# A change to a kernel

A Trainium2 kernel in raw Bass. Each change is traced through the code before it is run; then its result is given, and at the end why.

## The inputs

From the reference program:

~~~python
kernel_name = 'mk_audio_tower_d1_tok_audfeat512_r4_7a560d'
~~~

The reference program's inputs, by name, type and shape:

~~~text
x: float32 [8, 750, 128]
L0_tok_W: float32 [128, 640]
L0_tok_b: float32 [128]
L0_tok_gamma: float32 [128]
L0_tok_beta: float32 [128]
L0_attn_Wq: float32 [128, 128]
L0_attn_bq: float32 [128]
L0_attn_Wk: float32 [128, 128]
L0_attn_bk: float32 [128]
L0_ffn_pos_w: float32 [128, 1, 3]
L0_ffn_pos_b: float32 [128]
L0_ffn_qkv_w: float32 [384, 128]
L0_ffn_qkv_b: float32 [384]
L0_ffn_wo_w: float32 [128, 128]
L0_ffn_wo_b: float32 [128]
~~~

## The kernel

This version passes the check below. Parts that the changes do not touch are left out, as marked.

~~~python
from contextlib import ExitStack
import concourse.bass as bass
from concourse import mybir
P = 128
F32 = mybir.dt.float32
BF16 = mybir.dt.bfloat16
# ... lines 7 to 19 stand in the diff
FIRST, LAST_PERIOD = 8, 56
def audio_tower_kernel(nc: bass.Bass, x, tok_W, tok_b, tok_gamma, tok_beta, attn_Wq, attn_bq, attn_Wk, attn_bk,
                       pos_w, pos_b, qkv_w, qkv_b, wo_w, wo_b, out):
    B, T, C = x.shape
    TAPS = tok_W.shape[1] // C
    N = T - TAPS + 1
    H2 = N // 2
    NT = -(-N // P)
    NP = NT * P
    LAST = N - (NT - 1) * P
    XR = T // NT
    HEADS = 8
    D = C // HEADS
    DA = D + 1
    SCALE = float(C) ** -0.5
    EPS = 1e-5
    WEIGHT_LOADS = 16
# ... lines 37 to 43 stand in the diff
    def end_no(b, name):
        before = 0 if isinstance(b, int) and b == B - 1 else NF
        return (NF + NE) * (b + 1) - NE + before + END_NO[name]
    with ExitStack() as ctx:
        def sb(name, shape, dt=F32):
            return ctx.enter_context(nc.sbuf_tensor(name, shape, dt))
        def sem(name):
# ... lines 51 to 59 stand in the diff
        Wk_sb = sb("Wk_sb", [P, P])
        qkv_rows = sb("qkv_rows", [P, 3, P])
        qkv_cols = sb("qkv_cols", [P, 3, P])
        wo_rows = sb("wo_rows", [P, P])
        wo_cols = sb("wo_cols", [P, P])
        vec = sb("vec", [P, 6])
        qkvb = sb("qkvb", [P, 2, 1])
        posw = sb("posw", [P, 3])
        vb_row = sb("vb_row", [P, C])
        wob_row = sb("wob_row", [P, C])
        bq_s = sb("bq_s", [P, 1])
        q2b_s = sb("q2b_s", [P, 1])
        posw1 = sb("posw1", [P, 1])
# ... lines 73 to 76 left out
        hT = sb("hT", [P, B, NP])
        stats = sb("stats", [P, B, 2, 6])
# ... lines 79 to 81 left out
        bn_scale = sb("bn_scale", [P, 1])
        bn_tmp = sb("bn_tmp", [P, 1])
        bn_bias = sb("bn_bias", [P, 1])
        hb = sb("hb", [P, NP])
        h1 = sb("h1", [P, NT, P])
        h2 = sb("h2", [P, NT, P])
# ... lines 88 to 92 left out
        xn = sb("xn", [P, NT, P])
        xnT = sb("xnT", [P, NP])
        qT = sb("qT", [P, NP])
        kT = sb("kT", [P, N])
        att_sc = sb("att_sc", [P, N])
        neg_max = sb("neg_max", [P, 1])
        prob = sb("prob", [P, NP])
# ... lines 100 to 103 left out
        yn = sb("yn", [P, NT, P])
        yT = sb("yT", [P, NP + 1])
        y2a = sb("y2a", [P, N])
        y2b = sb("y2b", [P, N])
        y2T = sb("y2T", [P, NP])
        qf = sb("qf", [P, 2, N])
        rem = sb("rem", [P, 2, N])
        parts = sb("parts", [P, 2, 3, NP], BF16)
        v_rows = sb("v_rows", [P, NT, P])
        v_aug = sb("v_aug", [P, NT, HEADS, DA])
        stack = sb("stack", [P, 2, 2, NP], BF16)
        v_head = sb("v_head", [P, 2, NT, DA])
# ... lines 116 to 122 stand in the diff
        o_inv = sb("o_inv", [P, NT, HEADS])
        o_n = sb("o_n", [P, NT, HEADS, D])
        oT = sb("oT", [P, NP])
        proj = sb("proj", [P, NT, P])
        res = sb("res", [P, NT, P])
        s_w = sem("weights_loaded")
        s_xin = [sem(f"x_loaded{u}") for u in range(2)]
        s_mem = sem("memsets_done")
        s_id0 = sem("ident_zeroed")
        s_id = sem("ident_ready")
        s_wt = sem("weight_transposes")
# ... lines 134 to 144 left out
        s_drain = sem("job_copied_out")
        s_hb = sem("h_normalised")
# ... lines 147 to 151 left out
        s_xn = sem("xn_ready")
        s_yn = sem("yn_ready")
        s_nmax = sem("attn_max")
        s_prob = sem("attn_probs")
        s_rinv = sem("attn_inverse")
        s_h2 = sem("h2_tiles")
        s_resid = sem("residual_with_bias")
        s_y2a = sem("pos_conv_step1")
        s_y2b = sem("pos_conv_step2")
        s_y2 = sem("y2T_ready")
        s_p1 = sem("qk_part1")
# ... lines 163 to 168 stand in the diff
        s_vh = sem("v_head_ready")
        s_sc = sem("scores_ready")
        s_ta = sem("top_a_found")
# ... lines 172 to 177 stand in the diff
        s_pv = sem("head_output")
        s_o = sem("o_raw_ready")
        s_oinv = sem("o_inverse")
        s_on = sem("o_normalised")
        s_res = sem("result_ready")
        s_out = sem("result_stored")
        def halves(ap):
            return ap.rearrange("p (h n) -> p h n", h=2)
        def copied(eng, number):
            eng.wait_ge(s_drain, number + 1)
        def periods(eng_period, eng):
            for j in range(FIRST, TPB):
                eng_period(-1, j, front=0)
            for j in range(FIRST):
                eng_period(0, j, front=None)
            with eng.Fori(0, B - 1) as b:
                for j in range(FIRST, LAST_PERIOD):
                    eng_period(b, j, front=b + 1)
            for j in range(FIRST, LAST_PERIOD):
                eng_period(B - 1, j, front=None)
        def begun(b):
            return not (isinstance(b, int) and b < 0)
        def steps(b, j, lag):
            i = j - lag
# ... lines 202 to 207 stand in the diff
        @block.sync
        def _(sp):
            for dst, src in (
                (W_rows[:], tok_W.rearrange("o (c f) -> o c f", c=TAPS)),
                (Wq_sb[:], attn_Wq), (Wk_sb[:], attn_Wk),
                (qkv_rows[:], qkv_w.rearrange("(j o) i -> o j i", j=3)),
                (wo_rows[:], wo_w),
                (posw[:], pos_w.rearrange("c a k -> c (a k)")),
                (vb_row[:], qkv_b[2 * C:3 * C].partition_broadcast(P)),
                (wob_row[:], wo_b.partition_broadcast(P)),
            ):
                sp.dma_start(dst, src).then_inc(s_w, 16)
            for j in range(2):
                sp.dma_start(qkvb[:, j, :], qkv_b[C * j:C * (j + 1)].rearrange("(p a) -> p a", a=1)).then_inc(s_w, 16)
            for i, v in enumerate((tok_b, tok_gamma, tok_beta, attn_bq, attn_bk, pos_b)):
                sp.dma_start(vec[:, i:i + 1], v.rearrange("(p a) -> p a", a=1)).then_inc(s_w, 16)
            for u in range(2):
                sp.dma_start(x_sb[0:XR, u], x[u].rearrange("(t p) f -> p t f", p=XR)).then_inc(s_xin[u], 16)
            with sp.Fori(1, B // 2) as p:
                for u in range(2):
# ... lines 228 to 274 stand in the diff
            nc.gpsimd.memset(qT[:, N:NP], 0.0).then_inc(s_mem, 1)
            nc.gpsimd.memset(prob[:, N:NP], 0.0).then_inc(s_mem, 1)
            nc.gpsimd.memset(yT[:, 0:1], 0.0).then_inc(s_mem, 1)
            nc.gpsimd.memset(y2T[:, N:NP], 0.0).then_inc(s_mem, 1)
            nc.gpsimd.memset(parts[:, :, :, N:NP], 0.0).then_inc(s_mem, 1)
            nc.gpsimd.memset(pen[:, :, N:NP], 1.0).then_inc(s_mem, 1)
            nc.gpsimd.memset(v_aug[:, :, :, D:DA], 1.0).then_inc(s_mem, 1)
            pool.wait_ge(s_mem, 11)
            nc.gpsimd.affine_select(out=real[:], in_=real[:], compare_op=ALU.is_ge, fill=0.0, base=N - 1,
                                    pattern=[[-P, NT]], channel_multiplier=-1).then_inc(s_mem, 1)
            pool.wait_ge(s_w, 16 * WEIGHT_LOADS)
            nc.gpsimd.tensor_scalar(bq_s[:], vec[:, 3:4], SCALE, None, ALU.mult).then_inc(s_small, 1)
            nc.gpsimd.tensor_scalar(q2b_s[:], qkvb[:, 0, :], SCALE, None, ALU.mult).then_inc(s_small, 1)
            nc.gpsimd.tensor_scalar(posw1[:], posw[:, 1:2], 1.0, None, ALU.add).then_inc(s_small, 1)
            pool.wait_ge(s_bagg, 2)
            nc.gpsimd.tensor_tensor(tok_rstd[:], tok_ve[:], neg_half[:, 0:1], ALU.pow).then_inc(s_bpow, 1)
# ... lines 291 to 297 stand in the diff
                        pool.wait_ge(s_lve, 2 * fb + ln + 1)
# ... lines 299 to 317 stand in the diff
                        pool.wait_ge(s_rem, 2 * fb + w + 1)
# ... lines 319 to 326 stand in the diff
                                                vb_row[:].rearrange("p (h d) -> p h d", d=D), ALU.add).then_inc(s_v, 1)
            def period(b, j, front):
                i, n = steps(b, j, 1)
                if i is not None:
                    s = i % 2
                    if i % NT == 0:
                        u = (i // NT) % 2
                        if i % TPB == 0:
                            pool.wait_ge(s_v, NT * (b + i // TPB + 1))
                        if not (isinstance(b, int) and b == 0 and i < 2 * NT):
                            pool.wait_ge(s_pv, n - NT)
                        apart(nc.gpsimd.tensor_copy(v_head[:, u, :, :], v_aug[:, :, (i // NT) % HEADS, :])
# ... lines 339 to 347 stand in the diff
                    copied(pool, end_no(b, "out1"))
                    pool.wait_ge(s_out, 32 * b + 16)
                    for f in range(2):
                        nc.gpsimd.tensor_tensor(res[:, 3 * f:3 * f + 3, :].rearrange("p t c -> p (t c)"),
                                                proj[:, 3 * f:3 * f + 3, :].rearrange("p t c -> p (t c)"),
                                                hT[:, b, 3 * P * f:3 * P * (f + 1)], ALU.add).then_inc(s_res, 1)
            periods(period, pool)
        @block.tensor
        def _(pe):
            def mm(o, l, r, start=True, stop=True):
                return nc.tensor.matmul(o, lhsT=l, rhs=r, start=start, stop=stop, skip_group_check=True)
            pe.wait_ge(s_w, 16 * WEIGHT_LOADS)
            pe.wait_ge(s_id, 3)
            for c in range(TAPS):
                last = nc.tensor.transpose(pair[0][:, c // 3, P * (c % 3):P * (c % 3 + 1)], W_rows[:, c, :], ident[:])
            last.then_inc(s_wt, 1)
            for j in range(3):
                nc.tensor.transpose(pair[1][:, 0, P * j:P * (j + 1)], qkv_rows[:, j, :], ident[:])
            nc.tensor.transpose(pair[1][:, 1, 0:P], wo_rows[:], ident[:]).then_inc(s_wt, 1)
            pe.wait_ge(s_wc, 4)
            def tok(p, first):
                for u in range(2):
# ... lines 370 to 372 left out
                    for t in range(NT):
                        last = nc.tensor.transpose(pair[u][:, t // 3, XR * (t % 3):XR * (t % 3 + 1)],
                                                   x_sb[0:XR, u, t, :], ident[0:XR, 0:XR])
                    last.then_inc(s_xps, 1)
                for u in range(2):
                    pe.wait_ge(s_xT, 2 * p + u + 1)
                    if not first:
                        pe.wait_ge(s_h, 2 * p + u - 1)
                    for f in range(2):
                        for c in range(TAPS):
                            last = mm(pair[2 + u][:, f, 0:H2], W_cols[:, c, :], xT[:, u, H2 * f + c:H2 * f + c + H2],
                                      c == 0, c == TAPS - 1)
                    last.then_inc(s_conv, 1)
            tok(0, True)
            with pe.Fori(1, B // 2) as p:
# ... lines 388 to 396 stand in the diff
            HALF = (range(0, 4), range(4, NT))
            def job(b, j, slot, front):
                if front is not None and (j, slot) in FRONT:
                    name, fb = FRONT[j, slot], front
                    number = front_no(fb, name)
                elif begun(b) and (j, slot) in END:
                    name, fb = END[j, slot], b
# ... lines 404 to 421 stand in the diff
                    last = mm(bank[:, 0:H2], Wk_sb[:], xnT[:, tokens])
                elif kind == "S":
# ... lines 424 to 436 stand in the diff
                elif kind == "v":
                    for n, k in enumerate(HALF[half]):
# ... lines 439 to 445 stand in the diff
                last.then_inc(s_full, 1)
            def period(b, j, front):
                i, n = steps(b, j, 0)
# ... lines 449 to 488 stand in the diff
                    last.then_inc(s_pv, 1)
            periods(period, pe)
        @block.scalar
        def _(act):
            act.wait_ge(s_wt, 2)
            nc.scalar.activation(W_cols[:, 0:3, :], pair[0][:, 0, 0:3 * P], ACT.Copy).then_inc(s_wc, 1)
            nc.scalar.activation(W_cols[:, 3:TAPS, :], pair[0][:, 1, 0:(TAPS - 3) * P], ACT.Copy).then_inc(s_wc, 1)
            nc.scalar.activation(qkv_cols[:], pair[1][:, 0, 0:3 * P], ACT.Copy).then_inc(s_wc, 1)
            nc.scalar.activation(wo_cols[:], pair[1][:, 1, 0:P], ACT.Copy).then_inc(s_wc, 1)
            def tok(p, first):
                for u in range(2):
                    act.wait_ge(s_xps, 2 * p + u + 1)
                    if not first:
                        act.wait_ge(s_conv, 2 * p + u - 1)
                    nc.scalar.activation(halves(xT[:, u, :]), pair[u][:, :, 0:T // 2], ACT.Copy).then_inc(s_xT, 1)
                for u in range(2):
                    act.wait_ge(s_conv, 2 * p + u + 1)
                    nc.scalar.activation(halves(hT[:, 2 * p + u, 0:N]), pair[2 + u][:, :, 0:H2], ACT.Relu,
                                         bias=vec[:, 0:1]).then_inc(s_h, 1)
            tok(0, True)
            with act.Fori(1, B // 2) as p:
# ... lines 510 to 518 stand in the diff
                    number = front_no(fb, name)
                elif begun(b) and (j, slot) in END:
                    name, fb = END[j, slot], b
                    number = end_no(b, name)
# ... lines 523 to 528 stand in the diff
                tokens = slice(H2 * half, H2 * (half + 1))
                tiles = slice(4 * half, min(4 * half + 4, NT))
                width = P * (4, 2)[half]
                at = 4 * P * half
                wide, product = bank[:, 0:width], bank[:, 0:H2]
                if kind == "h_rows":
                    ins = nc.scalar.activation(h1[:, tiles, :], wide, ACT.Copy)
                elif kind == "xn_cols":
                    ins = nc.scalar.activation(xnT[:, at:at + width], wide, ACT.Copy)
                elif kind == "q":
                    ins = nc.scalar.activation(qT[:, tokens], product, ACT.Identity, bias=bq_s[:], scale=SCALE)
# ... lines 540 to 545 stand in the diff
                elif kind == "A":
                    act.wait_ge(s_rinv, NT * fb + t + 1)
                    if not (isinstance(fb, int) and t == 0):
                        act.wait_ge(s_h2, NT * fb + t)
                    ins = nc.scalar.activation(att[:], bank[:, 0:P], ACT.Copy, scale=row_inv[:])
# ... lines 551 to 558 stand in the diff
                elif kind == "o_cols":
                    ins = nc.scalar.activation(oT[:, at:at + width], wide, ACT.Copy)
                elif kind == "out":
# ... lines 562 to 567 stand in the diff
                    act.wait_ge(s_tb, n + 1)
                    if not (isinstance(b, int) and b == 0 and i < 2):
                        act.wait_ge(s_st, n - 1)
                    nc.scalar.activation(halves(pen[:, s, 0:N]), pair[s][:, :, 0:H2], ACT.Relu,
                                         bias=top_b[:, s, 7:8], scale=-1.0).then_inc(s_pen, 1)
                i, n = steps(b, j, 3)
                if i is not None:
                    act.wait_ge(s_st, n + 1)
                    if not (isinstance(b, int) and b == 0 and i < 2):
# ... lines 577 to 600 stand in the diff
                    for f in range(2):
                        nc.vector.bn_stats(stats[:, 2 * p + u, f, :], hT[:, 2 * p + u, H2 * f:H2 * (f + 1)]
                                           ).then_inc(s_bst, 1)
            dve.wait_ge(s_bst, 2 * B)
            nc.vector.bn_aggr(tok_mv[:], stats[:].rearrange("p b f s -> p (b f s)")).then_inc(s_bagg, 1)
            dve.wait_ge(s_bagg, 1)
            nc.vector.tensor_scalar(tok_ve[:], tok_mv[:, 1:2], EPS, None, ALU.add).then_inc(s_bagg, 1)
            dve.wait_ge(s_bpow, 1)
            dve.wait_ge(s_w, 16 * WEIGHT_LOADS)
            nc.vector.tensor_tensor(bn_scale[:], tok_rstd[:], vec[:, 1:2], ALU.mult).then_inc(s_bagg, 1)
            dve.wait_ge(s_bagg, 3)
            nc.vector.tensor_tensor(bn_tmp[:], tok_mv[:, 0:1], bn_scale[:], ALU.mult).then_inc(s_bagg, 1)
            dve.wait_ge(s_bagg, 4)
            nc.vector.tensor_tensor(bn_bias[:], vec[:, 2:3], bn_tmp[:], ALU.subtract).then_inc(s_bn, 1)
            dve.wait_ge(s_small, 3)
# ... lines 616 to 628 stand in the diff
                    for t in mv_at.get(at, ()):
                        dve.wait_ge(s_lst, NT * (2 * fb + ln) + t + 1)
                        apart(nc.vector.bn_aggr(ln_mv[:, t, :], ln_stats[:, t, :])).then_inc(s_lmv, 1)
                    if j == out_at:
                        if slot == "a":
                            dve.wait_ge(s_lmv, NT * (2 * fb + ln + 1))
                            dve.wait_ge(s_lrs, 2 * fb + ln + 1)
                        for t in range(3 * (slot == "b"), 3 * (slot == "b") + 3):
                            last = nc.vector.tensor_scalar(dst[:, t, :], src[:, t, :], ln_mv[:, t, 0:1],
# ... lines 638 to 672 stand in the diff
                started = not (isinstance(b, int) and b == 0 and i is not None and i < 2)
                if i is not None:
                    s = i % 2
                    scores = pair[s][:, :, 0:H2]
                    dve.wait_ge(s_sc, n + 1)
                    if started:
                        dve.wait_ge(s_shift, n - 1)
                    apart(nc.vector.max(top_a[:, s, :], scores)).then_inc(s_ta, 1)
                if front is not None:
                    front_ops(j, "a", front)
                if begun(b) and j == 52:
                    dve.wait_ge(s_o, (b + 1) * TPB)
                    nc.vector.reciprocal(o_inv[:].rearrange("p t h -> p (t h)"),
                                         o_raw[:, b].rearrange("p t (h d) -> p (t h) d", d=DA)[:, :, D]
                                         ).then_inc(s_oinv, 1)
                if i is not None:
                    dve.wait_ge(s_ta, n + 1)
                    apart(nc.vector.match_replace(rest[:], top_a[:, s, :], scores, -3.0e38)).then_inc(s_rest, 1)
                if front is not None:
                    front_ops(j, "b", front)
                if begun(b) and j == 52:
                    dve.wait_ge(s_oinv, b + 1)
                    nc.vector.tensor_tensor(o_n[:].rearrange("p t h d -> p (t h) d"),
                                            o_raw[:, b].rearrange("p t (h d) -> p (t h) d", d=DA)[:, :, 0:D],
                                            o_inv[:].rearrange("p t h -> p (t h)").unsqueeze(2).broadcast_to(
                                                [P, NT * HEADS, D]), ALU.mult).then_inc(s_on, 1)
                if i is not None:
# ... lines 700 to 702 left out
                    apart(nc.vector.max(top_b[:, s, :], rest[:])).then_inc(s_tb, 1)
# ... lines 704 to 707 left out
def kernel(**inputs):
# ... lines 709 to 714 left out
    for name in _INS:
        a = _np.ascontiguousarray(inputs[name])
        arrays[f"in_{name}_dram"] = a
        args.append(nc.dram_tensor(f"in_{name}_dram", a.shape, _mybir.dt.from_np(a.dtype), kind="ExternalInput").ap())
    for i, (shape, dtype) in enumerate(_OUTS):
        dt = _mybir.dt.from_np(_np.dtype(dtype))
        args.append(nc.dram_tensor(f"out_{i}_dram", shape, dt, kind="ExternalOutput").ap())
    audio_tower_kernel(nc, *args)
    r = _run(nc, [arrays], core_ids=[0])
    got = tuple(r.results[0][f"out_{i}_dram"] for i in range(len(_OUTS)))
    return got[0]
~~~

## The check

Each version is built for the chip and then run in the instruction-level simulator with its race detector on. The run must end, and the outputs must be finite and agree with the reference within bounds. A version can fail by a data race, a semaphore race, a deadlock, NaN or inf, wrong values, a read of memory that it has not written, or a refusal by the build. The simulator fills memory that was never written with NaN and refuses most reads of bytes that still belong to an earlier tile.

## Change 1, to the kernel above

~~~diff
--- before.py
+++ after.py
@@ -7,13 +7,17 @@
 ALU = mybir.AluOpType
 ACT = mybir.ActivationFunctionType
 AX = mybir.AxisListType
-FRONT = {(9, "F"): "h_rows0", (9, "G"): "h_rows1", (13, "F"): "xn_cols0", (13, "G"): "xn_cols1",
-         (14, "F"): "q0", (14, "G"): "q1", (15, "F"): "k0", (15, "G"): "k1"}
+S_AT = (15, 18, 21, 24, 27, 30)
+P_AT = tuple(j + 4 for j in S_AT)
+A_AT = tuple(j + 5 for j in S_AT)
+FRONT = {(8, "G"): "h_rows0", (9, "F"): "h_rows1", (12, "F"): "xn_cols0", (12, "G"): "xn_cols1",
+         (13, "F"): "q0", (13, "G"): "q1", (14, "F"): "k0", (14, "G"): "k1"}
 for _t in range(6):
-    FRONT |= {(16 + 3 * _t, "F"): f"S0.{_t}", (16 + 3 * _t, "G"): f"S1.{_t}",
-              (18 + 3 * _t, "F"): f"P0.{_t}", (18 + 3 * _t, "G"): f"P1.{_t}", (20 + 3 * _t, "F"): f"A0.{_t}"}
-FRONT |= {(39, "F"): "y_cols0", (39, "G"): "y_cols1", (41, "G"): "qh0", (42, "F"): "qh1", (42, "G"): "kh0",
-          (43, "F"): "kh1", (43, "G"): "v0", (44, "F"): "v1"}
+    FRONT |= {(S_AT[_t], "F"): f"S0.{_t}", (S_AT[_t], "G"): f"S1.{_t}",
+              (P_AT[_t], "F"): f"P0.{_t}", (P_AT[_t], "G"): f"P1.{_t}", (A_AT[_t], "F"): f"A0.{_t}"}
+Y_AT = A_AT[-1] + 1
+FRONT |= {(Y_AT + 2, "F"): "y_cols0", (Y_AT + 2, "G"): "y_cols1", (Y_AT + 4, "F"): "qh0", (Y_AT + 4, "G"): "qh1",
+          (Y_AT + 5, "F"): "kh0", (Y_AT + 5, "G"): "kh1", (Y_AT + 6, "F"): "v0", (Y_AT + 6, "G"): "v1"}
 END = {(53, "F"): "o_cols0", (53, "G"): "o_cols1", (54, "F"): "out0", (54, "G"): "out1"}
 FRONT_NO = {name: n for n, (_, name) in enumerate(sorted(FRONT.items()))}
 END_NO = {name: n for n, (_, name) in enumerate(sorted(END.items()))}
@@ -37,7 +41,10 @@
     TPB = HEADS * NT
     BIG = float(2.0 ** 80)
     assert N == 2 * H2 and XR * NT == T and C == P and H2 <= 512 and NT == 6 and B % 2 == 0
+    PAIRS = ((0, 0), (0, 1), (0, 2), (1, 0), (1, 1), (2, 0))
+    RQ = len(PAIRS) * D
     NF, NE = len(FRONT), len(END)
+    qk_parts = nc.dram_tensor("qk_parts", [B, 2, 3, C, NP], BF16, kind="Internal").ap()
     def front_no(fb, name):
         n = FRONT_NO[name]
         return n if isinstance(fb, int) and fb == 0 else (NF + NE) * fb - NE + n
@@ -51,9 +58,8 @@
             return ctx.enter_context(nc.semaphore(name))
         pair = [ctx.enter_context(nc.psum_tensor(f"pair{i}", [P, 2, 512], F32)) for i in range(4)]
         ident = sb("ident", [P, P])
-        neg_ident = sb("neg_ident", [P, P], BF16)
+        ident_bf = sb("ident_bf", [P, P], BF16)
         neg_big = sb("neg_big", [P, P], BF16)
-        ones_bf = sb("ones_bf", [P, P], BF16)
         W_rows = sb("W_rows", [P, TAPS, P])
         W_cols = sb("W_cols", [P, TAPS, P])
         Wq_sb = sb("Wq_sb", [P, P])
@@ -116,7 +122,7 @@
         top_a = sb("top_a", [P, 2, 8])
         top_b = sb("top_b", [P, 2, 8])
         rest = sb("rest", [P, 2, H2])
-        shift = sb("shift", [P, 2, P], BF16)
+        shift = sb("shift", [P, 2, RQ + 1], BF16)
         pen = sb("pen", [P, 2, NP], BF16)
         wT = sb("wT", [P, 2, 2, 3 * P])
         o_raw = sb("o_raw", [P, B, NT, HEADS * DA])
@@ -163,6 +169,7 @@
         s_rem = sem("qk_remainder")
         s_p2 = sem("qk_part2")
         s_p3 = sem("qk_part3")
+        s_stored = sem("parts_in_dram")
         s_seen = sem("parts_seen")
         s_v = sem("values_ready")
         s_stack = [sem(f"stack{u}_loaded") for u in range(2)]
@@ -172,6 +179,9 @@
         s_rest = sem("rest_ready")
         s_tb = sem("top_b_found")
         s_shift = sem("shift_ready")
+        s_ones = sem("row_of_ones")
+        s_row = sem("shift_row")
+        s_rowc = sem("shift_row_in_stack")
         s_pen = sem("penalty_ready")
         s_st = sem("masked_scoresT")
         s_wT = sem("weightsT_ready")
@@ -202,6 +212,10 @@
             if isinstance(b, int) and (b < 0 or (b == 0 and i < 0) or (b == B - 1 and i >= TPB)):
                 return None, None
             return i, b * TPB + i
+        def job_bank(front, number):
+            if isinstance(front, int):
+                return pair[number // 2 % 2][:, number % 2, :], 4
+            return pair[3][:, 0, :], 1
         def apart(ins):
             return ins.wait_op(s_id0, 2, "sem-ge")
         block = ctx.enter_context(nc.Block())
@@ -228,47 +242,64 @@
                     sp.wait_ge(s_xps, 2 * p + u - 1)
                     sp.dma_start(x_sb[0:XR, u], x[2 * p + u].rearrange("(t p) f -> p t f", p=XR)
                                  ).then_inc(s_xin[u], 16)
+            def store_parts(fb):
+                for w in range(2):
+                    sp.wait_ge(s_p1, 4 * fb + 2 * w + 2)
+                    sp.dma_start(qk_parts[fb, w, 0], parts[:, w, 0, :]).then_inc(s_stored, 16)
+                for w in range(2):
+                    sp.wait_ge(s_p2, 2 * fb + w + 1)
+                    sp.dma_start(qk_parts[fb, w, 1], parts[:, w, 1, :]).then_inc(s_stored, 16)
+                for w in range(2):
+                    sp.wait_ge(s_p3, 2 * fb + w + 1)
+                    sp.dma_start(qk_parts[fb, w, 2], parts[:, w, 2, :]).then_inc(s_stored, 16)
             def load_stack(b, h):
                 u, fb = h % 2, b + h // HEADS
                 if h % HEADS == 0:
-                    sp.wait_ge(s_p1, 2 * fb + 2)
-                    sp.wait_ge(s_p2, 2 * fb + 2)
-                    sp.wait_ge(s_p3, 2 * fb + 2)
+                    sp.wait_ge(s_stored, 96 * (fb + 1))
                     sp.sem_inc(s_seen, 1)
                 if not (isinstance(b, int) and b == 0 and h < 2):
                     sp.wait_ge(s_st, b * TPB + NT * (h - 1))
                 c = D * (h % HEADS)
-                for g in range(8):
-                    i, j = g // 3, g % 3
-                    sp.dma_start(stack[D * g:D * g + D, u, 0, :], parts[c:c + D, 0, i, :]).then_inc(s_stack[u], 16)
-                    sp.dma_start(stack[D * g:D * g + D, u, 1, :], parts[c:c + D, 1, j, :]).then_inc(s_stack[u], 16)
+                for i, (row, times) in enumerate(((0, 3), (3, 2), (5, 1))):
+                    sp.dma_start(stack[D * row:D * (row + times), u, 0, :],
+                                 qk_parts[fb, 0, i:i + 1, c:c + D, :].broadcast_to([times, D, NP])
+                                 ).then_inc(s_stack[u], 16)
+                for row, count in ((0, 3), (3, 2), (5, 1)):
+                    sp.dma_start(stack[D * row:D * (row + count), u, 1, :], qk_parts[fb, 1, 0:count, c:c + D, :]
+                                 ).then_inc(s_stack[u], 16)
             def batch(b):
-                for h in range(2, HEADS if isinstance(b, int) else HEADS + 2):
+                for h in range(2, HEADS):
                     load_stack(b, h)
+                if not isinstance(b, int):
+                    store_parts(b + 1)
+                    load_stack(b, HEADS)
+                    load_stack(b, HEADS + 1)
                 sp.wait_ge(s_res, 2 * b + 2)
                 sp.dma_start(out[b, 0:(NT - 1) * P, :].rearrange("(t p) c -> p t c", p=P), res[:, 0:NT - 1, :]
                              ).then_inc(s_out, 16)
                 sp.dma_start(out[b, (NT - 1) * P:N, :], res[0:LAST, NT - 1, :]).then_inc(s_out, 16)
             sp.sem_inc(s_out, 16)
+            store_parts(0)
             load_stack(0, 0)
             load_stack(0, 1)
             with sp.Fori(0, B - 1) as b:
                 batch(b)
             batch(B - 1)
             sp.wait_ge(s_out, 32 * B + 16)
+            sp.wait_ge(s_stored, 96 * B)
         @block.gpsimd
         def _(pool):
             nc.gpsimd.memset(ident[:], 0.0).then_inc(s_id0, 1)
-            nc.gpsimd.memset(neg_ident[:], 0.0).then_inc(s_id0, 1)
+            nc.gpsimd.memset(ident_bf[:], 0.0).then_inc(s_id0, 1)
             nc.gpsimd.memset(neg_big[:], 0.0).then_inc(s_id0, 1)
             pool.wait_ge(s_id0, 3)
             nc.gpsimd.affine_select(out=neg_big[:], in_=neg_big[:], compare_op=ALU.not_equal, fill=-BIG,
                                     base=0, pattern=[[-1, P]], channel_multiplier=1).then_inc(s_id, 1)
             nc.gpsimd.affine_select(out=ident[:], in_=ident[:], compare_op=ALU.not_equal, fill=1.0,
                                     base=0, pattern=[[-1, P]], channel_multiplier=1).then_inc(s_id, 1)
-            nc.gpsimd.affine_select(out=neg_ident[:], in_=neg_ident[:], compare_op=ALU.not_equal, fill=-1.0,
+            nc.gpsimd.affine_select(out=ident_bf[:], in_=ident_bf[:], compare_op=ALU.not_equal, fill=1.0,
                                     base=0, pattern=[[-1, P]], channel_multiplier=1).then_inc(s_id, 1)
-            nc.gpsimd.memset(ones_bf[:], 1.0).then_inc(s_mem, 1)
+            nc.gpsimd.memset(shift[:], 0.0).then_inc(s_mem, 1)
             nc.gpsimd.memset(real[:], 1.0).then_inc(s_mem, 1)
             nc.gpsimd.memset(neg_half[:], -0.5).then_inc(s_mem, 1)
             nc.gpsimd.memset(hb[:, N:NP], 0.0).then_inc(s_mem, 1)
@@ -291,7 +322,7 @@
             pool.wait_ge(s_mem, 12)
             pool.wait_ge(s_small, 3)
             def front_ops(j, fb):
-                for ln, at in ((0, 11), (1, 37)):
+                for ln, at in ((0, 10), (1, Y_AT)):
                     if j == at:
                         pool.wait_ge(s_lmv, NT * (2 * fb + ln + 1))
                         apart(nc.gpsimd.tensor_scalar(ln_ve[:], ln_mv[:, :, 1], EPS, None, ALU.add)).then_inc(s_lve, 1)
@@ -299,19 +330,18 @@
                         nc.gpsimd.tensor_tensor(ln_pow[:], ln_ve[:], neg_half[:], ALU.pow).then_inc(s_lpow, 1)
                         pool.wait_ge(s_lpow, 2 * fb + ln + 1)
                         nc.gpsimd.tensor_tensor(ln_rstd[:], ln_pow[:], real[:], ALU.mult).then_inc(s_lrs, 1)
-                if 20 <= j <= 35 and (j - 20) % 3 == 0:
-                    t = (j - 20) // 3
+                if j in A_AT:
+                    t = A_AT.index(j)
                     copied(pool, front_no(fb, f"A0.{t}"))
                     nc.gpsimd.tensor_tensor(h2[:, t, :], att[:], h1[:, t, :], ALU.add).then_inc(s_h2, 1)
-                if j == 38:
+                if j == Y_AT + 1:
                     pool.wait_ge(s_h2, NT * fb + NT)
                     for t in range(NT):
                         nc.gpsimd.tensor_tensor(hT[:, fb, P * t:P * (t + 1)], h2[:, t, :], wob_row[:], ALU.add
                                                 ).then_inc(s_resid, 1)
-                for w, name, at in ((0, "qh1", 43), (1, "kh1", 44)):
+                for w, name, at in ((0, "qh1", Y_AT + 5), (1, "kh1", Y_AT + 6)):
                     if j == at:
                         copied(pool, front_no(fb, name))
-                        pool.wait_ge(s_p1, 2 * fb + w + 1)
                         nc.gpsimd.tensor_tensor(rem[:, w, :], qf[:, w, :], parts[:, w, 0, 0:N], ALU.subtract
                                                 ).then_inc(s_rem, 1)
                     if j == at + 1:
@@ -319,8 +349,8 @@
                         pool.wait_ge(s_p2, 2 * fb + w + 1)
                         nc.gpsimd.tensor_tensor(parts[:, w, 2, 0:N], rem[:, w, :], parts[:, w, 1, 0:N], ALU.subtract
                                                 ).then_inc(s_p3, 1)
-                if j in (46, 47):
-                    f = j - 46
+                if j in (Y_AT + 8, Y_AT + 9):
+                    f = j - Y_AT - 8
                     copied(pool, front_no(fb, "v1"))
                     for t in range(3 * f, 3 * f + 3):
                         nc.gpsimd.tensor_tensor(v_aug[:, t, :, 0:D], v_rows[:, t, :].rearrange("p (h d) -> p h d", d=D),
@@ -339,9 +369,9 @@
                               ).then_inc(s_vh, 1)
                     pool.wait_ge(s_ta, n + 1)
                     if not (isinstance(b, int) and b == 0 and i < 2):
-                        pool.wait_ge(s_st, n - 1)
-                    apart(nc.gpsimd.tensor_scalar(shift[:, s, :], neg_ident[:], top_a[:, s, 0:1], 1.0,
-                                                  ALU.mult, ALU.mult)).then_inc(s_shift, 1)
+                        pool.wait_ge(s_row, n - 1)
+                    apart(nc.gpsimd.tensor_scalar(shift[:, s, RQ:RQ + 1], top_a[:, s, 0:1], -1.0, None, ALU.mult)
+                          ).then_inc(s_shift, 1)
                 if front is not None:
                     front_ops(j, front)
                 if begun(b) and j in (55,):
@@ -388,9 +418,8 @@
                 tok(p, False)
             pe.wait_ge(s_xT, B)
             pe.wait_ge(s_h, B)
-            bank = pair[3][:, 0, :]
             obank = pair[3][:, 1, 0:DA]
-            def turn(blocks, src):
+            def turn(bank, blocks, src):
                 for n, t in enumerate(blocks):
                     last = nc.tensor.transpose(bank[:, P * n:P * (n + 1)], src(t), ident[:])
                 return last
@@ -404,18 +433,21 @@
                     number = end_no(b, name)
                 else:
                     return
-                if not (isinstance(number, int) and number == 0):
+                kind = name.split(".")[0][:-1]
+                bank, in_turn = job_bank(front, number)
+                if in_turn == 1 or name in ("q0", "S0.0") or kind == "A":
                     pe.wait_ge(s_drain, number)
-                kind = name.split(".")[0][:-1]
+                elif number >= in_turn:
+                    pe.wait_ge(s_drain, number - in_turn + 1)
                 half = int(name.split(".")[0][-1])
                 t = int(name.split(".")[1]) if "." in name else None
                 tokens = slice(H2 * half, H2 * (half + 1))
                 if kind == "h_rows":
                     pe.wait_ge(s_hb, fb + 1)
-                    last = turn(HALF[half], lambda t: hb[:, P * t:P * (t + 1)])
+                    last = turn(bank, HALF[half], lambda t: hb[:, P * t:P * (t + 1)])
                 elif kind == "xn_cols":
                     pe.wait_ge(s_xn, fb + 1)
-                    last = turn(HALF[half], lambda t: xn[:, t, :])
+                    last = turn(bank, HALF[half], lambda t: xn[:, t, :])
                 elif kind == "q":
                     last = mm(bank[:, 0:H2], Wq_sb[:], xnT[:, tokens])
                 elif kind == "k":
@@ -424,13 +456,13 @@
                     last = mm(bank[:, 0:H2], qT[:, P * t:P * (t + 1)], kT[:, tokens])
                 elif kind == "P":
                     pe.wait_ge(s_prob, NT * fb + t + 1)
-                    last = turn(HALF[half], lambda j: prob[:, P * j:P * (j + 1)])
+                    last = turn(bank, HALF[half], lambda j: prob[:, P * j:P * (j + 1)])
                 elif kind == "A":
                     for k in range(NT):
                         last = mm(bank[:, 0:P], probT[:, k, :], xn[:, k, :], k == 0, k == NT - 1)
                 elif kind == "y_cols":
                     pe.wait_ge(s_yn, fb + 1)
-                    last = turn(HALF[half], lambda t: yn[:, t, :])
+                    last = turn(bank, HALF[half], lambda t: yn[:, t, :])
                 elif kind in ("qh", "kh"):
                     pe.wait_ge(s_y2, fb + 1)
                     last = mm(bank[:, 0:H2], qkv_cols[:, ("qh", "kh").index(kind), :], y2T[:, tokens])
@@ -439,7 +471,7 @@
                         last = mm(bank[:, P * n:P * (n + 1)], y2T[:, P * k:P * (k + 1)], qkv_cols[:, 2, :])
                 elif kind == "o_cols":
                     pe.wait_ge(s_on, fb + 1)
-                    last = turn(HALF[half], lambda t: o_n[:, t, :, :].rearrange("p h d -> p (h d)"))
+                    last = turn(bank, HALF[half], lambda t: o_n[:, t, :, :].rearrange("p h d -> p (h d)"))
                 elif kind == "out":
                     for n, k in enumerate(HALF[half]):
                         last = mm(bank[:, P * n:P * (n + 1)], oT[:, P * k:P * (k + 1)], wo_cols[:])
@@ -449,40 +481,49 @@
                 if i is not None:
                     s, u = i % 2, (i // NT) % 2
                     if i % NT == 0:
-                        pe.wait_ge(s_stack[u], 256 * (b * (HEADS // 2) + i // (2 * NT) + 1))
+                        pe.wait_ge(s_stack[u], 96 * (b * (HEADS // 2) + i // (2 * NT) + 1))
+                    if isinstance(b, int) and b == 0 and i == 0:
+                        pe.wait_ge(s_ones, 1)
+                        pe.wait_ge(s_drain, NF)
                     if not (isinstance(b, int) and b == 0 and i < 2):
                         pe.wait_ge(s_pen, n - 1)
                     for f in range(2):
-                        last = mm(pair[s][:, f, 0:H2], stack[:, u, 0, P * (i % NT):P * (i % NT + 1)],
-                                  stack[:, u, 1, H2 * f:H2 * (f + 1)])
+                        last = mm(pair[s][:, f, 0:H2], stack[0:RQ, u, 0, P * (i % NT):P * (i % NT + 1)],
+                                  stack[0:RQ, u, 1, H2 * f:H2 * (f + 1)])
                     last.then_inc(s_sc, 1)
                 job(b, j, "F", front)
                 i, n = steps(b, j, 2)
                 if i is not None:
                     s, u = i % 2, (i // NT) % 2
-                    pe.wait_ge(s_shift, n + 1)
+                    pe.wait_ge(s_rowc, n + 1)
                     pe.wait_ge(s_pen, n + 1)
                     if not (isinstance(b, int) and b == 0 and i < 1):
                         pe.wait_ge(s_wT, n)
                     for f in range(2):
                         o = pair[2][:, f, :]
-                        mm(o[:, 0:3 * P].rearrange("p (j q) -> p j q", j=3), ones_bf[:],
-                           shift[:, s:s + 1, :].broadcast_to([P, 3, P]), True, False)
                         for k in range(3):
                             keys = slice(P * (3 * f + k), P * (3 * f + k + 1))
                             dst = o[:, P * k:P * (k + 1)]
-                            mm(dst, stack[:, u, 1, keys], stack[:, u, 0, P * (i % NT):P * (i % NT + 1)], False, False)
-                            last = mm(dst, pen[:, s, keys], neg_big[:], False, k == 2)
+                            mm(dst, stack[0:RQ + 1, u, 1, keys], stack[0:RQ + 1, u, 0, P * (i % NT):P * (i % NT + 1)],
+                               True, False)
+                            last = mm(dst, pen[:, s, keys], neg_big[:], False, True)
                     last.then_inc(s_st, 1)
                 job(b, j, "G", front)
+                i, n = steps(b, j, 3)
+                if i is not None and not (isinstance(b, int) and b == 0 and i < 1):
+                    pe.wait_ge(s_o, n)
+                i, n = steps(b, j, 1)
+                if i is not None:
+                    pe.wait_ge(s_shift, n + 1)
+                    if not (isinstance(b, int) and b == 0 and i < 1):
+                        pe.wait_ge(s_rowc, n)
+                    mm(pair[3][0:RQ + 1, 1, P:2 * P], shift[:, i % 2, :], ident_bf[:]).then_inc(s_row, 1)
                 i, n = steps(b, j, 3)
                 if i is not None:
                     s, u = i % 2, (i // NT) % 2
                     if i % NT == 0:
                         pe.wait_ge(s_vh, b * HEADS + i // NT + 1)
                     pe.wait_ge(s_wT, n + 1)
-                    if not (isinstance(b, int) and b == 0 and i < 1):
-                        pe.wait_ge(s_o, n)
                     for k in range(NT):
                         last = mm(obank, wT[:, s, k // 3, P * (k % 3):P * (k % 3 + 1)], v_head[:, u, k, :],
                                   k == 0, k == NT - 1)
@@ -510,9 +551,7 @@
                 tok(p, False)
             act.wait_ge(s_bn, 1)
             act.wait_ge(s_small, 3)
-            act.wait_ge(s_mem, 11)
             act.wait_ge(s_mem, 12)
-            bank = pair[3][:, 0, :]
             def copy_out(b, j, slot, front):
                 if front is not None and (j, slot) in FRONT:
                     name, fb = FRONT[j, slot], front
@@ -523,6 +562,7 @@
                 else:
                     return
                 act.wait_ge(s_full, number + 1)
+                bank, _ = job_bank(front, number)
                 kind = name.split(".")[0][:-1]
                 half = int(name.split(".")[0][-1])
                 t = int(name.split(".")[1]) if "." in name else None
@@ -540,6 +580,8 @@
                 elif kind == "k":
                     ins = nc.scalar.activation(kT[:, tokens], product, ACT.Identity, bias=vec[:, 4:5])
                 elif kind == "S":
+                    if half == 0 and not (isinstance(fb, int) and t == 0):
+                        act.wait_ge(s_prob, NT * fb + t)
                     ins = nc.scalar.activation(att_sc[:, tokens], product, ACT.Copy)
                 elif kind == "P":
                     ins = nc.scalar.activation(probT[:, tiles, :], wide, ACT.Copy)
@@ -551,8 +593,14 @@
                 elif kind == "y_cols":
                     ins = nc.scalar.activation(yT[:, 1 + at:1 + at + width], wide, ACT.Copy)
                 elif kind == "qh":
+                    if half == 0 and not isinstance(fb, int):
+                        act.wait_ge(s_stored, 96 * fb)
+                    nc.scalar.activation(parts[:, 0, 0, tokens], product, ACT.Identity, bias=q2b_s[:], scale=SCALE
+                                         ).then_inc(s_p1, 1)
                     ins = nc.scalar.activation(qf[:, 0, tokens], product, ACT.Identity, bias=q2b_s[:], scale=SCALE)
                 elif kind == "kh":
+                    nc.scalar.activation(parts[:, 1, 0, tokens], product, ACT.Identity, bias=qkvb[:, 1, :]
+                                         ).then_inc(s_p1, 1)
                     ins = nc.scalar.activation(qf[:, 1, tokens], product, ACT.Identity, bias=qkvb[:, 1, :])
                 elif kind == "v":
                     ins = nc.scalar.activation(v_rows[:, tiles, :], wide, ACT.Copy)
@@ -562,6 +610,20 @@
                     ins = nc.scalar.activation(proj[:, tiles, :], wide, ACT.Copy)
                 ins.then_inc(s_drain, 1)
             def period(b, j, front):
+                if front is not None and j == FIRST:
+                    nc.scalar.activation(hb[:, 0:N], hT[:, front, 0:N], ACT.Identity, bias=bn_bias[:],
+                                         scale=bn_scale[:]).then_inc(s_hb, 1)
+                i, n = steps(b, j, 4)
+                if i is not None:
+                    h = (i // NT) % HEADS
+                    act.wait_ge(s_pv, n + 1)
+                    nc.scalar.activation(o_raw[:, b + i // TPB, i % NT, DA * h:DA * (h + 1)],
+                                         pair[3][:, 1, 0:DA], ACT.Copy).then_inc(s_o, 1)
+                i, n = steps(b, j, 2)
+                if i is not None:
+                    act.wait_ge(s_row, n + 1)
+                    nc.scalar.activation(stack[RQ:RQ + 1, (i // NT) % 2, 0, P * (i % NT):P * (i % NT + 1)],
+                                         pair[3][RQ:RQ + 1, 1, P:2 * P], ACT.Copy).then_inc(s_rowc, 1)
                 i, n = steps(b, j, 2)
                 if i is not None:
                     s = i % 2
@@ -577,24 +639,20 @@
                         act.wait_ge(s_pv, n - 1)
                     nc.scalar.activation(wT[:, i % 2], pair[2][:, :, 0:3 * P], ACT.Exp).then_inc(s_wT, 1)
                 copy_out(b, j, "F", front)
-                i, n = steps(b, j, 4)
-                if i is not None:
-                    h = (i // NT) % HEADS
-                    act.wait_ge(s_pv, n + 1)
-                    nc.scalar.activation(o_raw[:, b + i // TPB, i % NT, DA * h:DA * (h + 1)],
-                                         pair[3][:, 1, 0:DA], ACT.Copy).then_inc(s_o, 1)
                 copy_out(b, j, "G", front)
-                if front is not None and j == FIRST:
-                    nc.scalar.activation(hb[:, 0:N], hT[:, front, 0:N], ACT.Identity, bias=bn_bias[:],
-                                         scale=bn_scale[:]).then_inc(s_hb, 1)
-                if front is not None and 17 <= j <= 32 and (j - 17) % 3 == 0:
-                    t = (j - 17) // 3
+                if front is not None and j - 2 in S_AT:
+                    t = S_AT.index(j - 2)
                     act.wait_ge(s_nmax, NT * front + t + 1)
                     nc.scalar.activation(prob[:, 0:N], att_sc[:], ACT.Exp, bias=neg_max[:],
                                          accum_out=row_sum[:]).then_inc(s_prob, 1)
+                if front is not None and j == Y_AT + 2:
+                    copied(act, front_no(front, "y_cols1"))
+                    nc.scalar.activation(y2a[:], yT[:, 1:N + 1], ACT.Identity, bias=vec[:, 5:6],
+                                         scale=posw1[:]).then_inc(s_y2a, 1)
             periods(period, act)
         @block.vector
         def _(dve):
+            nc.vector.memset(stack[RQ:RQ + 1, :, 1, :], 1.0).then_inc(s_ones, 1)
             with dve.Fori(0, B // 2) as p:
                 for u in range(2):
                     dve.wait_ge(s_h, 2 * p + u + 1)
@@ -616,13 +674,13 @@
             def front_ops(j, slot, fb):
                 at = j, slot
                 for ln, src, dst, stats_at, mv_at, out_at, done in (
-                        (0, h1, xn, {(10, "a"): (0, 1, 2), (10, "b"): (3, 4, 5)}, {(11, "a"): range(NT)}, 12, s_xn),
-                        (1, h2, yn, {(21 + 3 * t, "b"): (t,) for t in range(NT)},
-                         {(22 + 3 * t, "a"): (t,) for t in range(NT)}, 38, s_yn)):
+                        (0, h1, xn, {(9, "b"): (0, 1, 2), (10, "a"): (3, 4, 5)}, {(10, "b"): range(NT)}, 11, s_xn),
+                        (1, h2, yn, {(A_AT[t] + 1, "a"): (t,) for t in range(NT)},
+                         {(A_AT[t] + 1, "b"): (t,) for t in range(NT)}, Y_AT + 1, s_yn)):
                     for t in stats_at.get(at, ()):
                         if ln == 0:
                             if t in (0, 3):
-                                copied(dve, front_no(fb, "h_rows1"))
+                                copied(dve, front_no(fb, f"h_rows{t // 3}"))
                         else:
                             dve.wait_ge(s_h2, NT * fb + t + 1)
                         nc.vector.bn_stats(ln_stats[:, t, :], src[:, t, :]).then_inc(s_lst, 1)
@@ -638,35 +696,27 @@
                                                            ln_rstd[:, t:t + 1], ALU.subtract, ALU.mult)
                         if slot == "b":
                             last.then_inc(done, 1)
-                if slot == "a" and 17 <= j <= 32 and (j - 17) % 3 == 0:
-                    t = (j - 17) // 3
+                if slot == "a" and j - 1 in S_AT:
+                    t = S_AT.index(j - 1)
                     copied(dve, front_no(fb, f"S1.{t}"))
                     nc.vector.tensor_reduce(neg_max[:], att_sc[:], AX.X, ALU.max, negate=True).then_inc(s_nmax, 1)
-                if slot == "a" and 18 <= j <= 33 and (j - 18) % 3 == 0:
-                    t = (j - 18) // 3
+                if slot == "a" and j - 3 in S_AT:
+                    t = S_AT.index(j - 3)
                     dve.wait_ge(s_prob, NT * fb + t + 1)
                     nc.vector.reciprocal(row_inv[:], row_sum[:]).then_inc(s_rinv, 1)
-                if at == (40, "a"):
-                    copied(dve, front_no(fb, "y_cols1"))
-                    nc.vector.tensor_scalar(y2a[:], yT[:, 1:N + 1], posw1[:], vec[:, 5:6], ALU.mult, ALU.add
-                                            ).then_inc(s_y2a, 1)
-                if at == (40, "b"):
+                if at == (Y_AT + 3, "a"):
                     dve.wait_ge(s_y2a, fb + 1)
                     nc.vector.scalar_tensor_tensor(y2b[:], yT[:, 0:N], posw[:, 0:1], y2a[:], ALU.mult, ALU.add
                                                    ).then_inc(s_y2b, 1)
-                if at == (41, "a"):
+                if at == (Y_AT + 3, "b"):
                     dve.wait_ge(s_y2b, fb + 1)
                     nc.vector.scalar_tensor_tensor(y2T[:, 0:N], yT[:, 2:N + 2], posw[:, 2:3], y2b[:],
                                                    ALU.mult, ALU.add).then_inc(s_y2, 1)
-                for w, name, one, two in ((0, "qh1", (43, "a"), (44, "b")), (1, "kh1", (44, "a"), (45, "a"))):
-                    if at == one:
-                        copied(dve, front_no(fb, name))
+                for w, at_w in ((0, (Y_AT + 6, "a")), (1, (Y_AT + 7, "a"))):
+                    if at == at_w:
+                        dve.wait_ge(s_rem, 2 * fb + w + 1)
                         if w == 0 and not isinstance(fb, int):
-                            for u in range(2):
-                                dve.wait_ge(s_stack[u], 256 * (HEADS // 2) * fb)
-                        nc.vector.tensor_copy(parts[:, w, 0, 0:N], qf[:, w, :]).then_inc(s_p1, 1)
-                    if at == two:
-                        dve.wait_ge(s_rem, 2 * fb + w + 1)
+                            dve.wait_ge(s_stored, 96 * fb)
                         nc.vector.tensor_copy(parts[:, w, 1, 0:N], rem[:, w, :]).then_inc(s_p2, 1)
             def period(b, j, front):
                 i, n = steps(b, j, 1)
~~~

### Trace

1. Inventory of the diff.
- The tables move jobs: S_AT 15..30, P_AT +4, A_AT +5, Y_AT 36.
- `PAIRS` gives RQ = 96, and DRAM `qk_parts` is new. `ident_bf` replaces `neg_ident`; `ones_bf` goes. `shift` becomes [P,2,97].
- New semaphores: `s_stored`, `s_ones`, `s_row`, `s_rowc`. `job_bank` gives four banks (pairs 0 and 1) to the prologue front and pair[3] bank 0 otherwise.
- SP stores parts to DRAM and loads stacks with six DMAs.
- Pool: memset of `shift`, new periods, and `shift` column 96.
- PE: new drain waits, K = 96/97 matmuls, and a row matmul into pair[3] bank 1, columns 128:256.
- ACT: `hb` and the o copy move to the front, where the new row copy stands too; direct parts writes; `y2a`.
- DVE: a memset of ones, new slots, and only part 1 of the split.

2. Job table. S falls at j mod 3 = 0 (15..30), P at 1 (19..34), A at 2 (20..35), y at 38, qh 40, kh 41, v 42. Is any key used twice? The residues differ, and 8..14, 38..42 and 53..54 are disjoint. NF = 8 + 30 + 8 = 46, so nothing is overwritten.

3. Prologue banks. Job n uses bank n mod 4 of pairs 0 and 1, and waits `s_drain, number - in_turn + 1`, that is n-3, so job n-4 is copied. Is the data also ready? q0 (number 4) reads xnT and waits drain 4; S0.0 (number 8) reads qT and kT and waits drain 8; kind A waits for all earlier drains, hence probT. P waits `s_prob`, y waits `s_yn`, qh/kh/v follow `s_y2`. Item 0 then writes pair[0] after `pe.wait_ge(s_drain, NF)`, with all 46 copied. Earlier token use of these banks is closed by `pe.wait_ge(s_xT, B)`. In the loop, in_turn is 1 and the wait is the full number.

4. Attention buffers. Exp t is at S+2. Copy S0 of t+1 at S+3 rewrites att_sc after the added `s_prob` wait. The DVE max read is already complete because exp waited `s_nmax`. prob is rewritten at S+5, after ACT met `s_full` for P1.t at S+4. row_sum is rewritten at S+5 after copy A.t, which waited `s_rinv`. DVE rewrites row_inv at S+6 after `s_prob` for exp t+1, issued after copy A.t. ScalarE's queue is strict FIFO by the Trainium skill's PSUM page, and its instructions here are also separated by the waits. probT is rewritten at S+7, after A.t's `s_full`. Every reuse is covered.

5. Layer norm. DVE (9,b) waits the drain of `h_rows0` (tiles 0..3) and reads tiles 0..2; (10,a) waits `h_rows1`; aggregation (10,b); Pool at 10; output 11; xn_cols 12. The second: h2 at 35, stats (36,a), aggregation (36,b), Pool 36, output 37, y 38. Pool waiting at 36 for `s_lmv` does not block DVE, because Pool has already released that period's shift. No cycle.

6. Position convolution. ACT writes y2a at 38 after the self wait on `y_cols1`; DVE (39,a) waits `s_y2a`, (39,b) waits `s_y2b`; qh at 40 waits `s_y2`. The zero column of yT is memset before `s_small`, on which DVE waited. `y2a` and `yT` of the next batch are written after ACT has seen qh's `s_full`, which follows `s_y2`.

7. Parts. ACT increments `s_p1` four times per batch; SP waits 4fb+2 then 4fb+4, matching qh0, qh1, kh0, kh1. Does Pool lose an order with the removed `s_p1` wait? It waits the drain of qh1 or kh1, incremented by an ACT instruction after the parts write. Rewriting: ACT at qh0 waits `s_stored, 96 * fb`, six DMAs of 16 per earlier batch. No DMA of batch fb can be issued before that ACT write increments `s_p1`, so no new increment can stand in for an old one. DVE waits the same count; Pool's part 3 follows `s_p2`. Pads are memset before `s_mem` 12, which ACT waited.

8. DRAM and stack. `load_stack` with h % 8 = 0 waits 96*(fb+1), the full completion of all stores; h = 9 follows on SP. Rows: slot 0 holds 3,2,1 copies of parts 0,1,2 and slot 1 holds 0..2, 0..1, 0. This is exactly PAIRS; dropped (1,2) and (2,1) terms are around 2^-24. Six DMAs give 96 per head, and PE waits 96*(4b + i//12 + 1): 96 for head 0 and head 1, 192 for head 2. Reuse waits `s_st` = 48b + 6(h-1), covering head h-2. A destination [48,NP] meets a source [3,16,NP]: element counts and order agree; whether the builder wants equal ranks is not settled by the printed lines. The partition remains dim 0 of the SBUF side, which is the legal form.

9. Row 96. DVE memsets it in slot 1 and PE waits `s_ones` before item 0. In slot 0, ACT writes row 96 from PSUM row 96 and PE's masked-score matmul waits `s_rowc, n + 1`. DMAs write partitions 0..95 only. The row matmul yields out[96,q] = shift[q,96] = -top_a[q] in bf16; columns 0..95 were memset to zero. Shift reuse waits `s_row, n - 1`; item n's slot was last read by item n-2. ACT's overwrite of slot 0 for item n comes long after item n-12, whose `s_st` ACT has waited.

10. Bank sharing in pair[3] bank 1. Can the PV matmul of period j (item j-3) write while ACT reads the row of item j-1? ACT in period j+1 first waits `s_pv` for item j-3, copies o, and only then copies the row. The next PE write, row j, waits `s_o` for item j-3 and `s_rowc` for item j-1. At j = 2, row 1 waits `s_rowc` 1; at j = 3, row 2 waits 2 and PV 0 follows; ACT reads row 2 in period 4 after `s_pv` 1. At the end, j = 49 of the last batch has no row matmul, yet ACT still reads row 47: the masked-score matmul of item 47 waits `s_rowc` 48 before PV 46. No collision. The `start` of the row matmul clears bits of the whole bank, but the PV group opens afterwards with its own start and finishes before the next row.

11. pair[2]. Each 128-column block now opens with start and closes before the next starts, so clearing bits harms no open group. The key pads of pen remain 1.0.

12. Cycle check, steady period j. ACT begins with PV j-4 and row j-2, both from PE period j-1. PE's S j needs pen j-2, whose `s_tb` is DVE period j-1. Row j-1 needs Pool shift j-1, hence DVE max j-1, hence S j-1. Pool at 42 waits `s_p2` from DVE (42,a), which needs Pool's rem at 41. SP's `store_parts(b+1)` ends after part 3 at 43; head 8 is needed at 48. `load_stack(b, 9)` waits `s_st` at 48b+48, period 49, needed at 54. No cycle.

13. v_aug is written at 44 and the last v_head copy from it is at 43 on Pool; each core handles its own partitions in order, and the read is earlier in that order. This write-after-read closes.

14. Weighing. The riskiest new access is ACT's row read beside PV in one bank; `act.wait_ge(s_pv, n + 1)` ahead of it and PE's `s_rowc` waits close it. The remaining doubt is builder acceptance of the DMA shapes of unequal rank. The forecast is a pass.

Verdict before the run: it passes the check (chance of passing: 84 in 100).

### Result

The version failed with a data race.

~~~text
RaceCondition: Single-core race (core 0)
WRITE(v_aug) without proper synchronization with prior op READ(v_aug) which is Pool instruction #126, but this WRITE is only synchronized with Pool instructions through #125.
Prior Instruction I-847 :  PL TensorCopy wait:S[ident_zeroed]>=2 out=[dt.float32@v_head_set+102:[[204, 128], [1, 102]]] in=[dt.float32@v_aug_set+119:[[816, 128], [136, 6], [1, 17]]]  update:S[v_head_ready]++1
Current Instruction I-864 :  PL TensorTensor wait:S[job_copied_out]>=R[Pool_tmp_861] out=[dt.float32@v_aug_set:[[816, 128], [17, 8], [1, 16]]] in=[dt.float32@v_rows_set:[[768, 128], [1, 128]], dt.float32@vb_row_set:[[128, 128], [1, 128]]] op=AluOpType.add  update:S[values_ready]++1
~~~

## Trying a fix

The message names two Pool instructions: I-847 (#126), the `v_head` copy reading `v_aug` at +119, head 7, and I-864, the add that rewrites `v_aug`; the latter is synchronized only through #125. Head 7 is item 42, copied in period 43. `if j in (Y_AT + 8, Y_AT + 9):` moved the adds from periods 46 and 47 to 44 and 45. In period 44 Pool's `s_row` wait of n-1 proves rows through item 41, so no shift issued after that copy; the `v1` drain proves no more. At 46 the old `s_st` wait reached item 43's shift. Issue order on Pool is no completion. The repair can wait for the copies themselves: `s_vh` stands at `HEADS * fb` after head 7. One wait at the first add serves both periods and keeps the new schedule.

~~~diff
--- before.py
+++ after.py
@@ -352,4 +352,6 @@
                 if j in (Y_AT + 8, Y_AT + 9):
                     f = j - Y_AT - 8
+                    if f == 0 and not isinstance(fb, int):
+                        pool.wait_ge(s_vh, HEADS * fb)
                     copied(pool, front_no(fb, "v1"))
                     for t in range(3 * f, 3 * f + 3):
~~~

Each batch makes eight counted `v_head` copies, and the next batch's head 0 is copied only in period 49, so in period 44 the wait for `HEADS * fb` covers exactly the copies of earlier batches. They are already issued, so no deadlock arises; the prologue has no reader and skips the wait. The remaining risk is a second fault behind this one, for instance in the shared bank of `pair[3]` or the DRAM round trip; the printed waits appear to close those. Chance of passing: 85 in 100.

The patched version passed the check.

The run confirms that the reported pair was the fault and that no second one hid behind it; the patched version was not run on a chip. The patch cures the fault: the first add now waits for the completed copies it overwrites, and the add of period 45 follows the same wait. It gives up only the freedom to start that add before those copies have ended; the moved schedule stays.

## Why change 1 failed

The rule is the race detector's: a Pool write is ordered only behind those Pool instructions that a wait or an explicit drain has covered, directly or through another engine. Before the change that cover was there, indirectly through `s_ta` and `s_st` at the later period and directly through Pool's own `s_rem` waits behind the `rem` writes of periods 43 and 44, and no wait on Pool named the copy.

On a chip only the checker objects: both operands start at partition 0, and the Trainium skill's GPSIMD page has each core start an instruction after finishing its own share of the previous one.

The trace in hindsight. Step 13 failed. It named the exact pair, "v_aug is written at 44 and the last v_head copy from it is at 43 on Pool", then closed it with per-core order on the chip. That argument says something about the hardware, but the check also runs a race detector, and no wait was quoted that covers the copy's completion.

What would have shown it is the kernel's own self waits on Pool, such as `pool.wait_ge(s_lpow, 2 * fb + ln + 1)`, together with a count through the other engines of what the period 44 waits imply: `dve.wait_ge(s_shift, n - 1)` with item 43 stops at shift 41, and the `s_p2` wait of period 43 reaches only the `rem` write just before the copy.

Step 14 then ranked the ACT row read as riskiest and left this pair out. The patched version passed with that row read unchanged.

To carry over. When a schedule change moves a write closer to an earlier read or write of its bytes on the same Pool queue, count which completed Pool instruction each wait before the write implies, through other engines too. Where both operands start on the same partition and each core works only on its own 16 partitions, per-core order answers for the chip, but not for the race detector.
